# A change to a kernel

A Trainium2 kernel in Tile. Each change is traced through the code before it is run; then its result is given, and at the end why.

## The inputs

From the reference program:

~~~python
kernel_name = 'mk_conv_preact_d2_conv_nhwc192_2ff76a'
~~~

The reference program's inputs, by name, type and shape:

~~~text
x: float32 [4, 64, 64, 192]
L0_conv_in_proj_weight: float32 [768, 192]
L0_conv_out_proj_weight: float32 [192, 384]
L0_conv_x_proj_weight: float32 [4, 44, 384]
L0_conv_dt_projs_weight: float32 [4, 384, 12]
L0_conv_dt_projs_bias: float32 [4, 384]
L0_conv_A_logs: float32 [1536, 16]
L0_conv_Ds: float32 [1536]
L0_conv_out_norm_weight: float32 [384]
L0_conv_out_norm_bias: float32 [384]
L1_conv_W_in: float32 [192, 768]
L1_conv_conv_w: float32 [384, 1, 3, 3]
L1_conv_conv_b: float32 [384]
L1_conv_W_x: float32 [384, 44]
L1_conv_W_dt: float32 [12, 384]
L1_conv_b_dt: float32 [384]
L1_conv_A_log: float32 [384, 16]
L1_conv_D_param: float32 [384]
L1_conv_W_out: float32 [384, 192]
L1_conv_gamma: float32 [384]
L1_conv_beta: float32 [384]
~~~

## The kernel

This version passes the check below. Parts that the changes do not touch are left out, as marked.

~~~python
import math
from contextlib import ExitStack
import numpy as np
import concourse.bass as bass
import concourse.tile as tile
from concourse import mybir
from concourse._compat import with_exitstack
F32 = mybir.dt.float32
AF = mybir.ActivationFunctionType
ALU = mybir.AluOpType
NB, HW, CH = 4, 64, 192
L = HW * HW
DI, NS, DR, KD = 384, 16, 12, 4
ND = DI // 128
CB, NC2 = 96, 2
LC = 512
NCH = L // LC
NG = 2
NXD = DR + 2 * NS
NX = 64
NJ = LC // 128
SEG = 128
# ... lines 23 to 30 left out
class Layer:
    def __init__(self, tc, ctx, consts, second, w, scratch, alive=None):
# ... lines 33 to 35 left out
        self.ident, self.group, self.onesm, self.one = consts
        self.xg_dram, self.bc_pool = scratch
        self.n_xp = 1 if second else KD
        wp = ctx.enter_context(tc.tile_pool(name=f"w{second:d}", bufs=1))
# ... lines 40 to 43 left out
        self.w_xp = load("w_xp", [128, ND, self.n_xp, NXD])
        self.w_dt = load("w_dt", [DR, self.n_xp, DI])
        self.b_dt = load("b_dt", [128, self.n_xp, ND])
        self.gamma = load("gamma", [128, ND])
        self.beta = load("beta", [128, ND])
# ... lines 49 to 55 left out
        self.dsum = wp.tile([128, ND], F32, name=f"dsum_{second:d}")
# ... lines 57 to 64 left out
        self.ln_eps = wp.tile([128, 1], F32, name=f"ln_eps_{second:d}")
# ... lines 66 to 70 left out
    def run(self, src, dst):
        tc = self.tc
        with tc.tile_pool(name="u", bufs=1) as pu:
            self.u = pu.tile([128, ND, L], F32, name="u")
            self.project(src)
            with tc.tile_pool(name="y", bufs=1) as py:
                self.y = py.tile([128, ND, L], F32, name="y")
                self.scans()
                self.finish(src, dst)
# ... lines 80 to 91 left out
                xl = pl.tile([128, LC // 128, CH], F32, name="xl")
                nc.sync.dma_start(xl, src[t * LC : (t + 1) * LC, :].rearrange("(j p) c -> p j c", p=128))
                for i in range(NC2):
                    tp = pt.tile([CB, LC], F32, name="tp")
# ... lines 96 to 99 left out
            mv = ps.tile([CB, NC2, 2], F32, name="mv")
# ... lines 101 to 111 left out
            rs = ps.tile([CB, NC2], F32, name="rs")
# ... lines 113 to 119 left out
            def in_proj(e, t):
                pp = pm.tile([128, LC], F32, name="pp")
                for i in range(NC2):
                    nc.tensor.matmul(
                        pp,
                        w_in[:, i, e * 128 : (e + 1) * 128],
                        xT[:, i, t * LC : (t + 1) * LC],
                        start=(i == 0),
                        stop=(i == NC2 - 1),
                    )
                return pp
# ... lines 131 to 145 left out
                        cp = pm.tile([128, LC], F32, name="pp")
# ... lines 147 to 161 left out
                zg = pl.tile([128, ND, LC], F32, name="zg", bufs=2)
# ... lines 163 to 165 left out
    def scans(self):
        nc, tc, second = self.tc.nc, self.tc, self.second
        with ExitStack() as ctx:
# ... lines 169 to 193 left out
                xp = ps_x.tile([NXD, LC], F32, name="xp")
# ... lines 195 to 200 left out
                rows = self.bc_pool.tile([2 * NS, LC], F32, name="rows")
# ... lines 202 to 247 left out
            ready = prepare(*items[0])
            carry = {}
            for at, (k, c, first) in enumerate(items):
                ws = 0 if second else k
                dt, dtu, cum, rows = ready
                yp = [ps_y.tile([128, LC], F32, name="yp") for _ in range(ND)]
                for g in range(NS // NG):
# ... lines 255 to 266 left out
                    if second:
                        for i in range(NG):
                            n = g * NG + i
                            for d in range(ND):
                                nc.scalar.activation(
# ... lines 272 to 274 left out
                                    bias=self.ln_q,
                                    scale=self.A[:, ws, d, n : n + 1],
# ... lines 277 to 304 left out
                    if g == 1 and at + 1 < len(items):
                        ready = prepare(*items[at + 1])
                for d in range(ND):
                    to = view(self.y[:, d, :], k, c)
                    if k == 0 and not short:
                        nc.vector.scalar_tensor_tensor(
                            to, view(self.u[:, d, :], k, c), self.dsum[:, d : d + 1], fold(yp[d]), ALU.mult, ALU.add
                        )
                    else:
                        nc.vector.tensor_add(to, to, fold(yp[d]))
    def finish(self, src, dst):
        nc, tc = self.tc.nc, self.tc
        with ExitStack() as ctx:
            pool = lambda name, bufs, **k: ctx.enter_context(tc.tile_pool(name=name, bufs=bufs, **k))
            pl, pw = pool("fl", 2), pool("fw", 2)
            pm = pool("fm", 4, space=bass.MemoryType.PSUM)
            po = pool("fo", 4, space=bass.MemoryType.PSUM)
            nj = LC // 128
            w_out = ctx.enter_context(tc.tile_pool(name="fc", bufs=1)).tile([128, ND, CH], F32, name="w_out")
            nc.sync.dma_start(w_out, self.w["w_out"])
            for t in range(NCH):
                pos = lambda a: a[t * LC : (t + 1) * LC, :].rearrange("(j p) c -> p j c", p=128)
                zg = pl.tile([128, ND, LC], F32, name="zg")
                nc.sync.dma_start(zg, self.xg_dram[t])
                xl = pl.tile([128, nj, CH], F32, name="xl")
                nc.sync.dma_start(xl, pos(src))
                yt = self.y[:, :, t * LC : (t + 1) * LC]
                mean = pm.tile([128, LC], F32, name="mean", tag="m")
                for d in range(ND):
                    nc.tensor.matmul(mean, self.onesm, yt[:, d, :], start=(d == 0), stop=(d == ND - 1))
                dif = pw.tile([128, ND, LC], F32, name="dif")
                nc.vector.tensor_sub(dif, yt, bc(mean, 1, ND))
                sq = pw.tile([128, ND, LC], F32, name="sq")
                nc.scalar.activation(sq, dif, AF.Square)
                var = pm.tile([128, LC], F32, name="var", tag="m")
                for d in range(ND):
                    nc.tensor.matmul(var, self.onesm, sq[:, d, :], start=(d == 0), stop=(d == ND - 1))
                rs = pw.tile([128, LC], F32, name="rs")
                nc.scalar.activation(rs, var, AF.Sqrt, bias=self.ln_eps)
                nc.vector.reciprocal(rs, rs)
                nc.vector.tensor_mul(dif, dif, bc(rs, 1, ND))
                for d in range(ND):
                    nc.vector.tensor_scalar(
                        dif[:, d, :], dif[:, d, :], self.gamma[:, d : d + 1], self.beta[:, d : d + 1], ALU.mult, ALU.add
                    )
                nc.vector.tensor_mul(dif, dif, zg)
                ot = pw.tile([128, nj, CH], F32, name="ot")
                for j in range(nj):
                    op = po.tile([128, CH], F32, name="op")
                    for d in range(ND):
                        nc.tensor.matmul(
                            op,
                            dif[:, d, j * 128 : (j + 1) * 128],
                            w_out[:, d, :],
                            start=(d == 0),
                            stop=(d == ND - 1),
                        )
                    nc.vector.tensor_add(ot[:, j, :], op, xl[:, j, :])
                nc.sync.dma_start(pos(dst), ot)
class FirstLayer:
    def __init__(self, tc, ctx, consts, w, gate, dram):
        nc = tc.nc
# ... lines 367 to 373 stand in the diff
            nc.sync.dma_start(t, w[name])
            return t
        self.w_xp = load("w_xq2", [128, ND, 2, 2 * NX])
        self.w_dt = load("w_dtb", [DR + 1, KD, DI])
        self.gamma = load("gamma", [128, ND])
        self.beta = load("beta", [128, ND])
        self.A = load("A_log", [128, KD, ND, NS])
        nc.scalar.activation(self.A, self.A, AF.Exp)
        nc.vector.tensor_scalar_mul(self.A, self.A, -1.0)
        self.xbias = load("x_bias2", [2 * NX, 1])
        self.ln_eps = wp.tile([128, 1], F32, name="ln_eps_f")
# ... lines 385 to 398 stand in the diff
        stats = ps.tile([CB, NC2, NCH, nc.vector.BN_STATS_DIM], F32, name="stats")
        for t in range(NCH):
            xl = pl.tile([128, LC // 128, CH], F32, name="xl")
            nc.sync.dma_start(xl, src[t * LC : (t + 1) * LC, :].rearrange("(j p) c -> p j c", p=128))
            for i in range(NC2):
                tp = pt.tile([CB, LC], F32, name="tp")
                for j in range(LC // 128):
                    nc.tensor.transpose(tp[:, j * 128 : (j + 1) * 128], xl[:, j, i * CB : (i + 1) * CB], self.ident)
                nc.scalar.copy(xT[:, i, t * LC : (t + 1) * LC], tp)
                nc.vector.bn_stats(stats[:, i, t, :], tp)
        mv = ps.tile([CB, NC2, 2], F32, name="mv")
        for i in range(NC2):
            nc.vector.bn_aggr(mv[:, i, :], stats[:, i].rearrange("p t s -> p (t s)"))
        g1 = pt.tile([CB, 2 * NC2], F32, name="g1", tag="tp")
        nc.tensor.matmul(g1, self.group, mv.rearrange("p i s -> p (i s)"), start=True, stop=True)
        gs = ps.tile([CB, NC2, 2], F32, name="gs")
        nc.vector.tensor_copy(gs.rearrange("p i s -> p (i s)"), g1)
        dm = ps.tile([CB, NC2], F32, name="dm")
        nc.vector.tensor_sub(dm, mv[:, :, 0], gs[:, :, 0])
        nc.vector.tensor_mul(dm, dm, dm)
        g2 = pt.tile([CB, NC2], F32, name="g2", tag="tp")
        nc.tensor.matmul(g2, self.group, dm, start=True, stop=True)
        rs = ps.tile([CB, NC2], F32, name="rs")
        nc.vector.tensor_add(rs, gs[:, :, 1], g2)
        nc.scalar.activation(rs, rs, AF.Sqrt, bias=self.gn_eps[:CB])
        nc.vector.reciprocal(rs, rs)
        for i in range(NC2):
            nc.vector.tensor_scalar_mul(w_in[:, i, :], w_in[:, i, :], rs[:, i : i + 1])
        bp = pt.tile([128, 2 * ND], F32, name="bp", tag="tp")
        for e in range(2 * ND):
            for i in range(NC2):
                nc.tensor.matmul(
                    bp[:, e : e + 1],
                    w_in[:, i, e * 128 : (e + 1) * 128],
                    gs[:, i, 0:1],
                    start=(i == 0),
                    stop=(i == NC2 - 1),
                )
        nc.vector.tensor_scalar_mul(self.bias, bp, -1.0)
    def in_proj(self, pp, e, t):
        for i in range(NC2):
            self.tc.nc.tensor.matmul(
                pp,
                self.w_in[:, i, e * 128 : (e + 1) * 128],
                self.xT[:, i, t * LC : (t + 1) * LC],
                start=(i == 0),
# ... lines 445 to 501 stand in the diff
            pool = lambda name, bufs, **k: ctx.enter_context(tc.tile_pool(name=name, bufs=bufs, **k))
            p1, p2, p3, p7 = pool("b1", 1), pool("b2", 2), pool("b3", 3), pool("b7", 7)
            pk = pool("ca", 2)
            ps_y = pool("psy", 1, space=bass.MemoryType.PSUM)
            ps_x = pool("psx", 3, space=bass.MemoryType.PSUM)
            ps_m = pool("psm", 2, space=bass.MemoryType.PSUM)
            ident = self.ident
            n8 = LC // HW
            def along(ap, k):
                return ap if k < 2 else ap[:, ::-1]
            def last(ap, k):
                return ap[..., LC - 1 : LC] if k < 2 else ap[..., 0:1]
            def rows(tile_, dram, k, c):
                if k % 2 == 0:
                    return [(tile_, dram[c * LC : (c + 1) * LC, :].rearrange("(j p) e -> p j e", p=128))]
                v = dram.rearrange("(h w) e -> w h e", w=HW)[c * n8 : (c + 1) * n8]
                v = v.rearrange("(j s) h e -> s h j e", s=2)
                return [(tile_[s * HW : (s + 1) * HW], v[s]) for s in range(2)]
            def load(name, dram, k, c):
                t = p1.tile([128, NJ, DI], F32, name=name)
                for to, of in rows(t, dram, k, c):
                    nc.sync.dma_start(to, of)
                return t
            class Item:
                def __init__(self, k, c):
                    self.k, self.c = k, c
                    self.yold = None
                    r0 = k // 2 * NX
                    self.rows = xp_dram[k % 2][r0 : r0 + NX, c * LC : (c + 1) * LC]
                    self.dp = [None] * ND
                    self.first = c == (0 if k < 2 else NCH - 1)
                def load_rows(self):
                    self.xd = p2.tile([NX, LC], F32, name="xd")
                    nc.sync.dma_start(self.xd, self.rows)
                def turn_b(self):
                    self.bp = ps_m.tile([128, NJ, NS], F32, name="bp", tag="m")
                    for j in range(NJ):
                        part = self.xd[32:48, j * 128 : (j + 1) * 128]
                        nc.tensor.transpose(self.bp[:, j, :], part, ident[32:48, 32:48])
# ... lines 541 to 551 left out
                def exp(self):
                    nc.scalar.activation(self.e, self.e, AF.Exp, scale=-1.0)
                def plus(self):
                    self.wl = p1.tile([128, ND, LC], F32, name="wl")
                    nc.gpsimd.tensor_scalar(self.wl, self.e, 1.0, 1.0, ALU.add, ALU.mult)
                def minus(self):
                    self.dt = p2.tile([128, ND, LC], F32, name="dt")
                    nc.gpsimd.tensor_scalar(self.dt, self.wl, -1.0, 1.0, ALU.add, ALU.mult)
                def log(self):
                    nc.scalar.activation(self.wl, self.wl, AF.Ln)
                def rest(self):
                    nc.gpsimd.tensor_tensor(self.e, self.e, self.dt, ALU.subtract)
                def total(self):
                    nc.gpsimd.tensor_tensor(self.e, self.e, self.wl, ALU.add)
# ... lines 566 to 571 left out
                def turn(self, b):
# ... lines 573 to 575 left out
                    self.tp[b] = ps_m.tile([128, LC], F32, name="tp", tag="m")
# ... lines 577 to 581 left out
                def times_u(self, b):
                    part = slice(b * LC, (b + 1) * LC)
# ... lines 584 to 586 left out
                def steps(self):
# ... lines 588 to 599 left out
            w_dt, uT_dram, xp_dram = self.w_dt, self.uT_dram, self.xp_dram
# ... lines 601 to 605 left out
            flat = [(it, n) for it in items for n in range(NS)]
            N = len(flat)
# ... lines 608 to 617 left out
            def decay(g):
                it, n = flat[g]
                as_[g] = p3.tile([128, ND, LC], F32, name="a")
                for d in range(ND):
                    scale = self.A[:, it.k, d, n : n + 1]
# ... lines 623 to 665 left out
            def end_y(it, b):
                if b == 0:
                    it.yt = p1.tile([128, NJ, DI], F32, name="yt")
# ... lines 669 to 677 left out
                    zs[t] = p1.tile([128, ND, LC], F32, name="zg")
# ... lines 679 to 681 left out
            with tc.manual_schedule(engines={nc.tensor.engine, nc.scalar.engine, nc.vector.engine, nc.gpsimd.engine}):
                tc.keep_in_program_order(nc.scalar.preload_act_table_set("natural_log_exp_and_others"))
                plan = {}
                for i, it in enumerate(items):
                    for ahead, n, engine, f in it.steps():
                        if i < ahead:
                            f()
                        else:
                            plan.setdefault((i - ahead) * NS + n, []).append((engine, f))
                for t in range(NCH):
                    for e in range(ND):
                        plan.setdefault(t * NS + 13 + e, []).append(("pe", lambda t=t, e=e: gate_in(t, e)))
                        plan.setdefault(t * NS + 15 + e, []).append(("act", lambda t=t, e=e: gate_out(t, e)))
# ... lines 695 to 698 left out
                items[0].yold = load("yold", self.y_dram, items[0].k, items[0].c)
# ... lines 700 to 705 left out
                LAG = 3
                late = []
                for g in range(N + LAG + 1):
# ... lines 709 to 718 left out
                    adds = [[] for _ in range(ND)]
                    if it is not None:
                        for at, b in (((LAG, 1), 0), ((LAG, 2), 1), ((LAG + 1, 0), 2)):
                            if at[0] == n:
                                adds[at[1]].append((start_y, it, b))
                    ready = [x for x in late if x <= g - LAG and (n > LAG or x // NS < i)][:2]
                    for j, (x, b) in enumerate((x, b) for x in ready for b in range(ND)):
                        adds[j // len(ready)].append((add_y, x, b))
                    late = [x for x in late if x not in ready]
                    for d in range(ND):
                        if g < N:
                            scan(g, d)
                        if d == 1:
                            prepare(g, "dve")
                        if before is not None and (n, d) in ((LAG - 1, 2), (LAG, 0), (LAG, 1)):
                            end_y(before, {2: 0, 0: 1, 1: 2}[d])
                            if (n, d) == (LAG, 1) and it is not None and it.yold is None:
                                it.yold = load("yold", self.y_dram, it.k, it.c)
                        if g + 1 < N:
                            turn_x(g + 1, d)
                        for f, *a in adds[d]:
                            f(*a)
                    if g < N:
                        prepare(g, "pe")
                        c_product(g)
                        late.append(g)
                        prepare(g, "pool")
                        if n == 5 and i + 1 < len(items) and items[i + 1].k % 2 == it.k % 2:
# ... lines 747 to 817 stand in the diff
        if dram is not None:
            shapes = {"dt": [128, ND, LC], "cum": [128, ND, LC], "dtuT": [128, NJ, DI], "bT": [128, NJ, NS]}
            shapes["rows"] = [NS, LC]
            self.dram = {n: dram.tile(shape, F32, name=f"{n}_{name}") for n, shape in shapes.items()}
    def shapes(self):
        nb = self.width // 128
        return {"dt": [128, ND, self.width], "cum": [128, ND, self.width], "dtuT": [128, nb, DI], "bT": [128, nb, NS]}
    def pieces(self, name, t):
        if self.whole is None:
            return [(t, self.dram[name])]
        of, n, r = self.whole.dram[name], self.width // KD, []
        if name in ("dt", "cum"):
            to = t.rearrange("p d (h k w) -> p d h k w", h=2, w=n)
            of = of.rearrange("p d (h k w) -> p d h k w", h=2, w=SEG)
            for d in range(ND):
                for h in range(2):
                    r.append((to[:, d, h], of[:, d, h, :, h * (SEG - n) : h * (SEG - n) + n]))
            return r
        for k in range(KD):
            block, at = divmod(k * n, 128)
            lo = 0 if k < 2 else SEG - n
            r.append((t[at : at + n, block, :], of[lo : lo + n, k, :]))
        return r
    def c_pieces(self, lo, hi, t):
        if self.whole is None:
            return [(t, self.dram["rows"][lo, :])]
        n = self.width // KD
        to = t.rearrange("p (h n k w) -> p h n k w", h=2, n=hi - lo, k=2)
        of = self.whole.dram["rows"][lo:hi, :].rearrange("n (h k w) -> h k n w", h=2, w=SEG)
        at = lambda h: slice(h * (SEG - n), h * (SEG - n) + n)
        return [(to[:, h, :, k, :], of[h, k][:, at(h)]) for h in range(2) for k in range(2)]
def halves(t):
    return t.rearrange("... (h w) -> ... h w", h=2)
def scan_add(nc, to, a, b, first, backward):
    along = (lambda v: v[:, ::-1]) if backward else (lambda v: v)
    nc.vector.tensor_tensor_scan(along(to), along(a), along(b), first, ALU.mult, ALU.add)
class SecondLayer(FirstLayer):
    CLASSES = ((0, 1, 2 * SEG), (1, 4, SEG), (4, 8, SEG // 2), (8, 16, SEG // 4))
    def __init__(self, tc, ctx, consts, w, dram, alive):
        nc = tc.nc
        self.tc, self.w, self.alive, self.dram = tc, w, alive, dram
        self.ident, self.group, self.one = consts
        wp = ctx.enter_context(tc.tile_pool(name="ws", bufs=1))
        def load(name, shape):
            t = wp.tile(shape, F32, name=f"{name}_s")
            nc.sync.dma_start(t, w[name])
            return t
        self.w_xp = load("w_xq", [128, ND, 1, NX])
        self.w_dt = load("w_dtb", [DR + 1, 1, DI])
        self.gamma = load("gamma", [128, ND])
        self.beta = load("beta", [128, ND])
# ... lines 869 to 873 left out
        self.A_half = wp.tile([128, 1, ND, NS], F32, name="A_half_s")
        nc.vector.tensor_scalar_mul(self.A_half, self.A, 0.5)
        self.A_max = wp.tile([128, len(self.CLASSES), ND], F32, name="A_max_s")
        for i, (lo, hi, _) in enumerate(self.CLASSES):
            nc.vector.tensor_reduce(self.A_max[:, i], self.A[:, 0, :, lo:hi], mybir.AxisListType.X, ALU.max)
        self.xbias = load("x_bias", [NX, 1])
        self.ln_eps = wp.tile([128, 1], F32, name="ln_eps_s")
# ... lines 881 to 889 left out
        for at in (0, SEG, 3 * SEG - 1, 4 * SEG - 1):
# ... lines 891 to 896 left out
    def run(self, batches):
        ucs = [self.dram.tile([128, 2, ND, LC], F32, name=f"uc{b}") for b in range(len(batches))]
        self.project([(src, y, gate, uc) for (src, _, y, gate), uc in zip(batches, ucs)])
        chunks = []
        for b in range(len(ucs)):
            main, ext = (Chunk(f"{name}{b}", LC, self.dram) for name in "ME")
            chunks.append([main, ext, Chunk(f"S{b}", LC // 2, whole=main), Chunk(f"Q{b}", LC // 4, whole=main)])
        self.prepare(ucs, chunks)
        self.scans(chunks, [y for _, _, y, _ in batches])
        self.finish(batches)
    def project(self, batches):
        nc, tc = self.tc.nc, self.tc
        with ExitStack() as ctx:
            pool = lambda name, bufs, **k: ctx.enter_context(tc.tile_pool(name=name, bufs=bufs, **k))
            px, pl, ps, pg = pool("xT", 2), pool("ld", 3), pool("st", 2), pool("zg", 1)
            pm = pool("pm", 4, space=bass.MemoryType.PSUM)
            pt = pool("pt", 2, space=bass.MemoryType.PSUM)
            pq = pool("pq", 2, space=bass.MemoryType.PSUM)
            pc, pa, pu = pool("pad", 2), pool("acc", 3), pool("uh", 3)
            rows = LC // HW
            half = NCH // 2
            def normed(src):
                self.xT = px.tile([CB, NC2, L], F32, name="xT")
                self.w_in = ps.tile([CB, NC2, 2 * DI], F32, name="w_in")
                self.bias = ps.tile([128, 2 * ND], F32, name="bias")
                self.norm(src, pl, ps, pt)
                return self.xT, self.w_in, self.bias
            ready = normed(batches[0][0])
            for b, (_, y, gate, uc_dram) in enumerate(batches):
                xT, w_in, bias = ready
                uc = pg.tile([128, 2, ND, LC], F32, name="uc")
                def in_proj(e, t):
                    self.xT, self.w_in = xT, w_in
                    return self.in_proj(pm.tile([128, LC], F32, name="pp"), e, t)
                for e in range(ND):
# ... lines 932 to 936 left out
                    for t in range(NCH):
                        nc.scalar.activation(
# ... lines 939 to 941 left out
                            bias=bias[:, e : e + 1],
# ... lines 943 to 970 left out
                            du = pl.tile([128, NJ, 128], F32, name="du")
# ... lines 972 to 980 left out
                        zg = pl.tile([128, LC], F32, name="zg")
# ... lines 982 to 1000 left out
            def start(uc_dram, r):
                uc = p3.tile([128, ND, LC], F32, name="uc")
                nc.sync.dma_start(uc, uc_dram[:, r])
                xp = ps_x.tile([NX, LC], F32, name="xp")
                for d in range(ND):
                    nc.tensor.matmul(xp, self.w_xp[:, d, 0, :], uc[:, d, :], start=(d == 0), stop=(d == ND - 1))
                xd = p3.tile([NX, LC], F32, name="xd")
                nc.scalar.activation(xd, xp, AF.Identity, bias=self.xbias)
                e = p3.tile([128, ND, LC], F32, name="e")
                for d in range(ND):
                    nc.scalar.activation(e[:, d, :], dt_rows(xd, d), AF.Abs)
                nc.scalar.activation(e, e, AF.Exp, scale=-1.0)
                wl = p2.tile([128, ND, LC], F32, name="wl")
                dt = p3.tile([128, ND, LC], F32, name="dt")
                nc.gpsimd.tensor_scalar(wl, e, 1.0, 1.0, ALU.add, ALU.mult)
                nc.gpsimd.tensor_scalar(dt, wl, -1.0, 1.0, ALU.add, ALU.mult)
                nc.gpsimd.tensor_tensor(e, e, dt, ALU.subtract)
                nc.scalar.activation(wl, wl, AF.Ln)
                nc.gpsimd.tensor_tensor(e, e, wl, ALU.add)
                return uc, xd, e, dt
# ... lines 1021 to 1054 left out
                    tp = ps_t.tile([128, DI], F32, name="tp")
# ... lines 1056 to 1076 left out
    def scans(self, batches, ys):
        nc, tc = self.tc.nc, self.tc
        with ExitStack() as ctx:
# ... lines 1080 to 1085 left out
            LAG = 2
            HALF = LC // 2
# ... lines 1088 to 1092 left out
            N, PER = len(flat), len(flat) // len(batches)
# ... lines 1094 to 1101 left out
            def by_state(g, of, to, func, scale=1.0, bias=0.0):
# ... lines 1103 to 1115 left out
                A = self.A if scale == 1.0 else self.A_half
# ... lines 1117 to 1152 left out
            def scan(g, d):
# ... lines 1154 to 1158 left out
                if it.name[0] == "E":
                    for k in range(KD):
                        part = slice(k * SEG, (k + 1) * SEG)
                        scan_add(nc, h[:, d, part], a[:, d, part], x[:, part], ends[b][:, d, k : k + 1], k >= 2)
                    return
                for k in range(2):
                    part = slice(k * HALF, (k + 1) * HALF)
# ... lines 1166 to 1178 left out
            def add_y(g, b):
                it, states, _ = flat[g]
                w = it.width // KD
                for q in range(b * NJ, (b + 1) * NJ):
                    k, d = divmod(q, ND)
                    rows = slice(0, w) if k < 2 else slice(SEG - w, SEG)
                    for i in range(len(states)):
                        at = k // 2 * HALF + i * 2 * w + k % 2 * w
# ... lines 1187 to 1206 left out
            def end_y(b):
                y = p1.tile([128, NJ, DI], F32, name="ytm")
                for i in range(ND):
                    to = y.rearrange("p j e -> p (j e)")[:, i * LC : (i + 1) * LC]
# ... lines 1211 to 1223 left out
            def store_next():
                to, of = stores.pop(0)
                nc.gpsimd.dma_start(to, of, accum_op=ALU.add)
            with tc.manual_schedule(engines={nc.tensor.engine, nc.scalar.engine, nc.vector.engine, nc.gpsimd.engine}):
                tc.keep_in_program_order(nc.scalar.preload_act_table_set("exp_and_others"))
                for it in batches[0]:
# ... lines 1230 to 1239 left out
                for g in range(N + LAG + 1):
                    b, n = divmod(g, PER)
                    for at, i in ((4, 0), (6, 2), (7, 1), (8, 3)):
                        if n == at and b + 1 < len(batches):
                            load(batches[b + 1][i])
# ... lines 1245 to 1247 left out
                    for q in (g + 1, g + 2):
                        if q < N and (q - g == 2) == (len(flat[q][1]) == 4):
                            weight(q)
                            decay(q)
                    if n == 3 and 0 < b < len(batches):
                        start_y()
                    ready = [g - LAG] if LAG <= g < N + LAG else []
                    if n == LAG and b > 0:
                        ready = []
                    elif n == 3 and b > 0:
                        ready = [g - 3, g - 2]
                    for d in range(ND):
# ... lines 1260 to 1265 left out
                        for q in ready:
                            (ext_y if flat[q][0].name[0] == "E" else add_y)(q, d)
                    if g < N:
                        c_product(g)
                    if n == LAG and b > 0:
                        end_y(b - 1)
                while stores:
                    store_next()
@with_exitstack
def two_layer_vmamba(ctx: ExitStack, tc, x, out, ident, group, w0, w1):
    nc = tc.nc
    cp = ctx.enter_context(tc.tile_pool(name="const", bufs=1))
    dr = ctx.enter_context(tc.tile_pool(name="dram", bufs=1, space=bass.MemoryType.DRAM))
    bc_pool = ctx.enter_context(tc.tile_pool(name="rows", bufs=4, space=bass.MemoryType.DRAM))
    ident_t = cp.tile([128, 128], F32, name="ident")
    nc.sync.dma_start(ident_t, ident)
    group_t = cp.tile([CB, CB], F32, name="group")
    nc.sync.dma_start(group_t, group)
    onesm = cp.tile([128, 128], F32, name="onesm")
    nc.vector.memset(onesm, 1.0 / DI)
    one = cp.tile([128, 1], F32, name="one")
    nc.vector.memset(one, 1.0)
# ... lines 1288 to 1305 stand in the diff
    with tc.tile_pool(name="alive", bufs=1, space=bass.MemoryType.PSUM) as pa:
        row = pa.tile([1, 128], F32, name="row")
        nc.tensor.transpose(row, alive, ident_t)
        top = cp.tile([1, 1], F32, name="top_all")
        nc.vector.tensor_reduce(top, row, mybir.AxisListType.X, ALU.max)
        nc.vector.tensor_scalar(top, top, ALL_ZERO, None, ALU.is_gt)
        nc.vector.tensor_copy(flag, top)
    more = nc.values_load(flag, min_val=0, max_val=1, skip_runtime_bounds_check_because="it is 0 or 1")
    with tc.If(more > 0):
        with ExitStack() as c2:
            layer = Layer(tc, c2, consts, True, w1, (gate, bc_pool))
            for b in range(NB):
                layer.run(mid[b], out[b])
def _arrays(i):
    c = lambda a: np.ascontiguousarray(a)
    a = {name: np.asarray(v) for name, v in i.items()}
    order = list(range(DR)) + [DR + t * NS + n for n in range(NS) for t in range(2)]
    chan = lambda v: c(v.reshape(ND, 128).T)
    def layer(p, w_in, xp, w_dt, b_dt, a_log, d, w_out, gamma, beta):
        k = xp.shape[0]
        return {
            f"{p}w_in": c(w_in.reshape(NC2, CB, 2 * DI).transpose(1, 0, 2)),
            f"{p}w_xp": c(xp[:, order, :].reshape(k, NXD, ND, 128).transpose(3, 2, 0, 1)),
# ... lines 1329 to 1332 left out
            f"{p}w_out": c(w_out.reshape(ND, 128, CH).transpose(1, 0, 2)),
            f"{p}gamma": chan(gamma),
            f"{p}beta": chan(beta),
        }
    f, s = (lambda n: a["L0_conv_" + n]), (lambda n: a["L1_conv_" + n])
    r = {
        "x": c(a["x"].reshape(NB, L, CH)),
        "ident": np.eye(128, dtype=np.float32),
        "group": np.kron(np.eye(CB // 6), np.full((6, 6), 1 / 6)).astype(np.float32),
    }
    r |= layer(
# ... lines 1344 to 1346 left out
    r |= layer(
        "w1_", s("W_in"), s("W_x").T[None], s("W_dt").T[None], s("b_dt")[None],
        s("A_log"), s("D_param"), s("W_out"), s("gamma"), s("beta"),
    )
    xp = np.zeros((KD, NX, DI), np.float32)
    x0 = f("x_proj_weight")
    xp[:, :DR], xp[:, 32:48], xp[:, 48:] = x0[:, :DR], x0[:, DR : DR + NS], x0[:, DR + NS :]
    pairs = np.stack([np.concatenate([xp[i], xp[i + 2]]) for i in range(2)])
    r["w0_w_xq2"] = c(pairs.reshape(2, 2 * NX, ND, 128).transpose(3, 2, 0, 1))
    one = np.zeros((NX, 1), np.float32)
    one[DR] = 1
    r["w0_x_bias2"] = np.concatenate([one, one])
# ... lines 1359 to 1361 left out
    xp = np.zeros((NX, DI), np.float32)
    x1 = s("W_x").T
    xp[:DR], xp[32:48], xp[48:] = x1[:DR], x1[DR : DR + NS], x1[DR + NS :]
    r["w1_w_xq"] = c(xp.reshape(1, NX, ND, 128).transpose(3, 2, 0, 1))
    r["w1_x_bias"] = one
# ... lines 1367 to 1372 left out
def kernel(**inputs):
# ... lines 1374 to 1382 left out
    w0, w1 = ({n[3:]: v for n, v in aps.items() if n.startswith(p)} for p in ("w0_", "w1_"))
# ... lines 1384 to 1387 left out
~~~

## The check

Each version is built for the chip and then run in the instruction-level simulator with its race detector on. The run must end, and the outputs must be finite and agree with the reference within bounds. A version can fail by a data race, a semaphore race, a deadlock, NaN or inf, wrong values, a read of memory that it has not written, or a refusal by the build. The simulator fills memory that was never written with NaN and refuses most reads of bytes that still belong to an earlier tile. Tile gives a tile its slot at its first write; tiles of one tag take their slots in the order in which the code first writes them, while other ready work may be reordered; a deadlock over slots is found when the kernel is built.

## Change 1, to the kernel above

~~~diff
--- before.py
+++ after.py
@@ -367,7 +367,7 @@
         self.tc, self.w = tc, w
         self.ident, self.group, self.one = consts
         self.gate = gate
-        self.uT_dram, self.y_dram, self.xp_dram = dram
+        self.uT_dram, self.ys, self.xp_dram = dram
         wp = ctx.enter_context(tc.tile_pool(name="wf", bufs=1))
         def load(name, shape):
             t = wp.tile(shape, F32, name=f"{name}_f")
@@ -385,14 +385,35 @@
         nc.vector.memset(self.ln_eps, 1e-6)
         self.gn_eps = wp.tile([128, 1], F32, name="gn_eps_f")
         nc.vector.memset(self.gn_eps, GN_EPS)
-    def run(self, src, dst):
+    def run(self, srcs, dsts):
         with self.tc.tile_pool(name="xT", bufs=1) as px:
             self.xT = px.tile([CB, NC2, L], F32, name="xT")
             self.w_in = px.tile([CB, NC2, 2 * DI], F32, name="w_in")
             self.bias = px.tile([128, 2 * ND], F32, name="bias")
-            self.project(src)
-            self.scans()
-        self.finish([(src, dst, self.y_dram, self.gate)])
+            for b in range(len(srcs) + 1):
+                self.between([(srcs[b - 1], dsts[b - 1], self.ys[b - 1], self.gate)] if b else [], srcs[b : b + 1], b)
+                if b < len(srcs):
+                    self.y_dram = self.ys[b]
+                    self.scans()
+    def between(self, done, todo, b):
+        tc = self.tc
+        with ExitStack() as ctx:
+            pool = lambda name, bufs, **k: ctx.enter_context(tc.tile_pool(name=name, bufs=bufs, **k))
+            psum = lambda name, bufs: pool(name, bufs, space=bass.MemoryType.PSUM)
+            steps = []
+            if done:
+                few = 4 if todo else 10
+                sbuf = pool("fy", few), pool("fz", few), pool("fl", 3), pool("fs", 2), pool("fw", 2)
+                banks = (2, 2) if todo else (4, 4)
+                steps.append(self.finish_steps(done, sbuf, (psum("fm", banks[0]), psum("fo", banks[1])), pool("fc", 1)))
+            if todo:
+                banks = (2, 2) if done else (3, 4)
+                pm, pt = psum("pm", banks[0]), psum("pt", banks[1])
+                steps.append(self.project_steps(todo[0], self.ys[b], pool("ld", 2 if done else 3), pool("st", 1), pm, pt))
+            while steps:
+                for g in list(steps):
+                    if next(g, None) is None:
+                        steps.remove(g)
     def norm(self, src, pl, ps, pt):
         nc, xT, w_in = self.tc.nc, self.xT, self.w_in
         nc.sync.dma_start(w_in, self.w["w_in"])
@@ -445,57 +466,53 @@
                 stop=(i == NC2 - 1),
             )
         return pp
-    def project(self, src):
-        nc, tc = self.tc.nc, self.tc
-        with ExitStack() as ctx:
-            pool = lambda name, bufs, **k: ctx.enter_context(tc.tile_pool(name=name, bufs=bufs, **k))
-            pl, ps = pool("ld", 3), pool("st", 1)
-            pm = pool("pm", 3, space=bass.MemoryType.PSUM)
-            pt = pool("pt", 2, space=bass.MemoryType.PSUM)
-            pq = pool("pq", 2, space=bass.MemoryType.PSUM)
-            d4 = ps.tile([128, KD, DI], F32, name="d4")
-            nc.sync.dma_start(d4, self.w["D_rows"].partition_broadcast(128))
-            dsum = ps.tile([128, DI], F32, name="dsum")
-            nc.vector.tensor_add(dsum, d4[:, 0, :], d4[:, 1, :])
-            nc.vector.tensor_add(dsum, dsum, d4[:, 2, :])
-            nc.vector.tensor_add(dsum, dsum, d4[:, 3, :])
-            self.norm(src, pl, ps, pt)
-            xw = ps.tile([2 * NX, L], F32, name="xw")
-            rows = LC // HW
-            for t in range(NCH):
-                u = pl.tile([128, ND, LC], F32, name="u")
+    def project_steps(self, src, y, pl, ps, pm, pt):
+        nc = self.tc.nc
+        d4 = ps.tile([128, KD, DI], F32, name="d4")
+        nc.sync.dma_start(d4, self.w["D_rows"].partition_broadcast(128))
+        dsum = ps.tile([128, DI], F32, name="dsum")
+        nc.vector.tensor_add(dsum, d4[:, 0, :], d4[:, 1, :])
+        nc.vector.tensor_add(dsum, dsum, d4[:, 2, :])
+        nc.vector.tensor_add(dsum, dsum, d4[:, 3, :])
+        self.norm(src, pl, ps, pt)
+        yield True
+        xw = ps.tile([2 * NX, L], F32, name="xw")
+        rows = LC // HW
+        for t in range(NCH):
+            u = pl.tile([128, ND, LC], F32, name="u")
+            for e in range(ND):
+                pp = self.in_proj(pm.tile([128, LC], F32, name="pp"), e, t)
+                nc.scalar.activation(u[:, e, :], pp, AF.Identity, bias=self.bias[:, e : e + 1])
+            ut = pl.tile([128, NJ, DI], F32, name="ut")
+            du = pl.tile([128, NJ, DI], F32, name="du")
+            for j in range(NJ):
+                q = pt.tile([128, DI], F32, name="q", tag="tp")
                 for e in range(ND):
-                    pp = self.in_proj(pm.tile([128, LC], F32, name="pp"), e, t)
-                    nc.scalar.activation(u[:, e, :], pp, AF.Identity, bias=self.bias[:, e : e + 1])
-                ut = pl.tile([128, NJ, DI], F32, name="ut")
-                du = pl.tile([128, NJ, DI], F32, name="du")
-                for j in range(NJ):
-                    q = pq.tile([128, DI], F32, name="q")
-                    for e in range(ND):
-                        nc.tensor.transpose(
-                            q[:, e * 128 : (e + 1) * 128], u[:, e, j * 128 : (j + 1) * 128], self.ident
-                        )
-                    nc.scalar.copy(ut[:, j, :], q)
-                    nc.vector.tensor_mul(du[:, j, :], q, dsum)
-                at = lambda a: a[t * LC : (t + 1) * LC, :].rearrange("(j p) e -> p j e", p=128)
-                nc.sync.dma_start(at(self.uT_dram), ut)
-                nc.sync.dma_start(at(self.y_dram), du)
-                for by_col in range(2):
-                    xp = pm.tile([2 * NX, LC], F32, name="xp", tag="pp")
-                    for d in range(ND):
-                        nc.tensor.matmul(
-                            xp, self.w_xp[:, d, by_col, :], u[:, d, :], start=(d == 0), stop=(d == ND - 1)
-                        )
-                    if by_col:
-                        to = xw.rearrange("p (w h) -> p h w", h=HW)[:, t * rows : (t + 1) * rows, :]
-                        of = xp.rearrange("p (h w) -> p h w", w=HW)
-                        nc.vector.tensor_scalar(to, of, self.xbias, None, ALU.add)
-                    else:
-                        xh = pl.tile([2 * NX, LC], F32, name="xh")
-                        nc.vector.tensor_scalar(xh, xp, self.xbias, None, ALU.add)
-                        nc.sync.dma_start(self.xp_dram[0][:, t * LC : (t + 1) * LC], xh)
-            for c in range(NCH):
-                nc.sync.dma_start(self.xp_dram[1][:, c * LC : (c + 1) * LC], xw[:, c * LC : (c + 1) * LC])
+                    nc.tensor.transpose(
+                        q[:, e * 128 : (e + 1) * 128], u[:, e, j * 128 : (j + 1) * 128], self.ident
+                    )
+                nc.scalar.copy(ut[:, j, :], q)
+                nc.vector.tensor_mul(du[:, j, :], q, dsum)
+            at = lambda a: a[t * LC : (t + 1) * LC, :].rearrange("(j p) e -> p j e", p=128)
+            nc.sync.dma_start(at(self.uT_dram), ut)
+            nc.sync.dma_start(at(y), du)
+            for by_col in range(2):
+                xp = pm.tile([2 * NX, LC], F32, name="xp", tag="pp")
+                for d in range(ND):
+                    nc.tensor.matmul(
+                        xp, self.w_xp[:, d, by_col, :], u[:, d, :], start=(d == 0), stop=(d == ND - 1)
+                    )
+                if by_col:
+                    to = xw.rearrange("p (w h) -> p h w", h=HW)[:, t * rows : (t + 1) * rows, :]
+                    of = xp.rearrange("p (h w) -> p h w", w=HW)
+                    nc.vector.tensor_scalar(to, of, self.xbias, None, ALU.add)
+                else:
+                    xh = pl.tile([2 * NX, LC], F32, name="xh")
+                    nc.vector.tensor_scalar(xh, xp, self.xbias, None, ALU.add)
+                    nc.sync.dma_start(self.xp_dram[0][:, t * LC : (t + 1) * LC], xh)
+            yield True
+        for c in range(NCH):
+            nc.sync.dma_start(self.xp_dram[1][:, c * LC : (c + 1) * LC], xw[:, c * LC : (c + 1) * LC])
     def scans(self):
         nc, tc = self.tc.nc, self.tc
         with ExitStack() as ctx:
@@ -747,71 +764,87 @@
                             q = items[i + 1]
                             q.yold = load("yold", self.y_dram, q.k, q.c)
     def finish(self, batches):
-        nc, tc = self.tc.nc, self.tc
         with ExitStack() as ctx:
-            pool = lambda name, bufs, **k: ctx.enter_context(tc.tile_pool(name=name, bufs=bufs, **k))
-            py, pz, pl, ps, pw = pool("fy", 10), pool("fz", 10), pool("fl", 3), pool("fs", 2), pool("fw", 3)
-            pm = pool("fm", 4, space=bass.MemoryType.PSUM)
-            po = pool("fo", 4, space=bass.MemoryType.PSUM)
-            w_out = ctx.enter_context(tc.tile_pool(name="fc", bufs=1)).tile([128, ND, CH], F32, name="w_out")
-            nc.sync.dma_start(w_out, self.w["w_out"])
-            pos = lambda a, t: a[t * LC : (t + 1) * LC, :].rearrange("(j p) c -> p j c", p=128)
-            def start(y, gate):
-                yts, zgs = [], []
-                for t in range(NCH):
-                    yt = py.tile([128, NJ, DI], F32, name="yt")
-                    nc.sync.dma_start(yt, pos(y, t))
-                    yts.append(yt)
-                    zg = pz.tile([128, ND, LC], F32, name="zg")
-                    nc.sync.dma_start(zg, gate[t])
-                    nc.scalar.activation(zg, zg, AF.Silu)
-                    zgs.append(zg)
-                for lo, hi in ((0, 2), (2, NCH)):
-                    n = (hi - lo) * NJ
-                    mv = ps.tile([128, n, 2], F32, name=f"mv{lo}")
-                    for t in range(lo, hi):
-                        st = pw.tile([128, NJ, nc.vector.BN_STATS_DIM], F32, name="st")
-                        for j in range(NJ):
-                            nc.vector.bn_stats(st[:, j, :], yts[t][:, j, :])
-                            nc.vector.bn_aggr(mv[:, (t - lo) * NJ + j, :], st[:, j, :])
-                    rs = ps.tile([128, n], F32, name=f"rs{lo}")
-                    nc.scalar.activation(rs, mv[:, :, 1], AF.Sqrt, bias=self.ln_eps)
-                    nc.vector.reciprocal(rs, rs)
-                    for t in range(lo, hi):
-                        for j in range(NJ):
-                            i = (t - lo) * NJ + j
-                            part = yts[t][:, j, :]
-                            nc.gpsimd.tensor_scalar(part, part, mv[:, i, 0:1], rs[:, i : i + 1], ALU.subtract, ALU.mult)
-                return yts, zgs
-            ready = start(batches[0][2], batches[0][3])
-            for b, (src, dst, _, _) in enumerate(batches):
-                yts, zgs = ready
-                for t in range(NCH):
-                    yt, zg = yts[t], zgs[t]
-                    xl = pl.tile([128, NJ, CH], F32, name="xl")
-                    nc.sync.dma_start(xl, pos(src, t))
-                    v = pw.tile([128, ND, LC], F32, name="v")
-                    for d in range(ND):
-                        vp = pm.tile([128, LC], F32, name="vp")
-                        for j in range(NJ):
-                            nc.tensor.transpose(
-                                vp[:, j * 128 : (j + 1) * 128], yt[:, j, d * 128 : (d + 1) * 128], self.ident
-                            )
-                        nc.scalar.activation(
-                            v[:, d, :], vp, AF.Identity, bias=self.beta[:, d : d + 1], scale=self.gamma[:, d : d + 1]
-                        )
-                    nc.vector.tensor_mul(v, v, zg)
-                    ot = pw.tile([128, NJ, CH], F32, name="ot")
+            pool = lambda name, bufs, **k: ctx.enter_context(self.tc.tile_pool(name=name, bufs=bufs, **k))
+            sbuf = pool("fy", 10), pool("fz", 10), pool("fl", 3), pool("fs", 2), pool("fw", 3)
+            banks = [pool(name, 4, space=bass.MemoryType.PSUM) for name in ("fm", "fo")]
+            for _ in self.finish_steps(batches, sbuf, banks, pool("fc", 1)):
+                pass
+    def finish_steps(self, batches, sbuf, banks, pc):
+        nc = self.tc.nc
+        py, pz, pl, ps, pw = sbuf
+        pm, po = banks
+        w_out = pc.tile([128, ND, CH], F32, name="w_out")
+        nc.sync.dma_start(w_out, self.w["w_out"])
+        pos = lambda a, t: a[t * LC : (t + 1) * LC, :].rearrange("(j p) c -> p j c", p=128)
+        def start(y, gate):
+            r = []
+            for t in range(NCH):
+                yt = py.tile([128, NJ, DI], F32, name="yt")
+                nc.sync.dma_start(yt, pos(y, t))
+                zg = pz.tile([128, ND, LC], F32, name="zg")
+                nc.sync.dma_start(zg, gate[t])
+                nc.scalar.activation(zg, zg, AF.Silu)
+                r.append([yt, zg])
+            for lo, hi in ((0, 2), (2, NCH)):
+                n = (hi - lo) * NJ
+                mv = ps.tile([128, n, 2], F32, name=f"mv{lo}")
+                for t in range(lo, hi):
+                    st = pw.tile([128, NJ, nc.vector.BN_STATS_DIM], F32, name="st")
                     for j in range(NJ):
-                        op = po.tile([128, CH], F32, name="op")
-                        for d in range(ND):
-                            nc.tensor.matmul(
-                                op, v[:, d, j * 128 : (j + 1) * 128], w_out[:, d, :], start=(d == 0), stop=(d == ND - 1)
-                            )
-                        nc.vector.tensor_add(ot[:, j, :], op, xl[:, j, :])
-                    nc.sync.dma_start(pos(dst, t), ot)
-                    if t == NCH // 2 and b + 1 < len(batches):
-                        ready = start(batches[b + 1][2], batches[b + 1][3])
+                        nc.vector.bn_stats(st[:, j, :], r[t][0][:, j, :])
+                        nc.vector.bn_aggr(mv[:, (t - lo) * NJ + j, :], st[:, j, :])
+                rs = ps.tile([128, n], F32, name=f"rs{lo}")
+                nc.scalar.activation(rs, mv[:, :, 1], AF.Sqrt, bias=self.ln_eps)
+                nc.vector.reciprocal(rs, rs)
+                off = ps.tile([128, n], F32, name=f"off{lo}")
+                nc.vector.scalar_tensor_tensor(off, mv[:, :, 0], -1.0, rs, ALU.mult, ALU.mult)
+                for t in range(lo, hi):
+                    part = slice((t - lo) * NJ, (t - lo + 1) * NJ)
+                    r[t] += [rs[:, part], off[:, part]]
+            return r
+        def gated(yt, zg, rs, off):
+            for j in range(NJ):
+                part = yt[:, j, :]
+                nc.scalar.activation(part, part, AF.Identity, scale=rs[:, j : j + 1], bias=off[:, j : j + 1])
+            v = pw.tile([128, ND, LC], F32, name="v")
+            for d in range(ND):
+                vp = pm.tile([128, LC], F32, name="vp")
+                for j in range(NJ):
+                    nc.tensor.transpose(
+                        vp[:, j * 128 : (j + 1) * 128], yt[:, j, d * 128 : (d + 1) * 128], self.ident
+                    )
+                nc.scalar.activation(
+                    v[:, d, :], vp, AF.Identity, bias=self.beta[:, d : d + 1], scale=self.gamma[:, d : d + 1]
+                )
+            nc.vector.tensor_mul(v, v, zg)
+            return v
+        def out(src, dst, t, v):
+            xl = pl.tile([128, NJ, CH], F32, name="xl")
+            nc.sync.dma_start(xl, pos(src, t))
+            ot = pw.tile([128, NJ, CH], F32, name="ot")
+            for j in range(NJ):
+                op = po.tile([128, CH], F32, name="op")
+                for d in range(ND):
+                    nc.tensor.matmul(
+                        op, v[:, d, j * 128 : (j + 1) * 128], w_out[:, d, :], start=(d == 0), stop=(d == ND - 1)
+                    )
+                nc.vector.tensor_add(ot[:, j, :], op, xl[:, j, :])
+            nc.sync.dma_start(pos(dst, t), ot)
+        flat = [(b, t) for b in range(len(batches)) for t in range(NCH)]
+        ready = {0: start(*batches[0][2:])}
+        yield True
+        v = gated(*ready[0][0])
+        for i, (b, t) in enumerate(flat):
+            if t == NCH // 2 and b + 1 < len(batches):
+                ready[b + 1] = start(*batches[b + 1][2:])
+            more = None
+            if i + 1 < len(flat):
+                b1, t1 = flat[i + 1]
+                more = gated(*ready[b1][t1])
+            out(batches[b][0], batches[b][1], t, v)
+            v = more
+            yield True
 class Chunk:
     def __init__(self, name, width, dram=None, whole=None):
         self.name, self.width, self.whole = name, width, whole
@@ -1288,18 +1321,16 @@
     mid = [dr.tile([L, CH], F32, name=f"mid{b}") for b in range(NB)]
     gate = dr.tile([NCH, 128, ND, LC], F32, name="gate")
     consts = (ident_t, group_t, onesm, one)
-    y = dr.tile([L, DI], F32, name="y")
+    ys = [dr.tile([L, DI], F32, name=f"y{b}") for b in range(NB)]
     with ExitStack() as c0:
         uT = dr.tile([L, DI], F32, name="uT")
         xp = [dr.tile([2 * NX, L], F32, name=f"xp{i}") for i in range(2)]
-        layer = FirstLayer(tc, c0, (ident_t, group_t, one), w0, gate, (uT, y, xp))
-        for b in range(NB):
-            layer.run(x[b], mid[b])
+        layer = FirstLayer(tc, c0, (ident_t, group_t, one), w0, gate, (uT, ys, xp))
+        layer.run([x[b] for b in range(NB)], mid)
     alive = cp.tile([128, 1], F32, name="alive")
     nc.vector.memset(alive, -3.0e38)
     with ExitStack() as c1:
         gates = [gate] + [dr.tile([NCH, 128, ND, LC], F32, name=f"gate{b}") for b in range(1, NB)]
-        ys = [y] + [dr.tile([L, DI], F32, name=f"y{b}") for b in range(1, NB)]
         layer = SecondLayer(tc, c1, (ident_t, group_t, one), w1, dr, alive)
         layer.run([(mid[b], out[b], ys[b], gates[b]) for b in range(NB)])
     flag = cp.tile([1, 1], mybir.dt.int32, name="flag")
~~~

### Trace

1. Hunks in order.
 - `FirstLayer.__init__`: `dram` now unpacks to `self.uT_dram, self.ys, self.xp_dram`.
 - `run(self, srcs, dsts)`: the pool `xT` spans all batches. For b = 0..4 it calls `between(...)`, and for b < 4 it sets `self.y_dram` and calls `scans()`.
 - `between`: builds pools fy, fz, fl, fs, fw, fm, fo, fc for finishing b-1, and ld, st, pm, pt for projecting b, then steps the two generators in turn.
 - `project` becomes `project_steps`. Tile `q` moves to tag `tp` in pt, y becomes an argument, and it yields after `norm` and after each t.
 - `finish` becomes a wrapper over `finish_steps`. Normalisation moves from GpSimd to `nc.scalar.activation` with a new `off` tile, and `gated` runs one t ahead of `out`.
 - Top level: `ys` is made up front, and `layer.run` is called once.

2. New names. `self.y_dram` is read in `scans` by `load("yold", self.y_dram, ...)`. It is set by `self.y_dram = self.ys[b]` just before `self.scans()`. Batch b's y is written by `nc.sync.dma_start(at(y), du)` with `y = self.ys[b]`. SecondLayer receives `ys[b]` in its batch tuples and never uses `self.ys`. `batches[0][2:]` gives (y, gate), matching `start(y, gate)`. The names resolve.

3. The generator loop. `next(g, None) is None` removes a generator once it is exhausted, and all yields are True. `project_steps` yields 1 + 8 times and its tail (the `xp_dram[1]` stores) runs on the tenth call. `finish_steps` yields 1 + 8 times. Both drain before the ExitStack closes.

4. PSUM banks. Middle b: fm 2 (vp), fo 2 (op), pm 2 (pp, with xp on tag pp), pt 2 (tp, q, g1, g2 and bp, all on tag tp). Each tile is at most 512 fp32, one bank, so the sum is 8 of 8. b = 0: 3 + 4 = 7. b = 4: 4 + 4 = 8. The count fits.

5. SBUF per partition for a middle b.
 - xT pool: 2·4096·4 = 32768, plus w_in 6144, plus bias, about 39.0 KB.
 - Layer weights: 3072 + 6144 + 768 and small tiles, about 10.1 KB. Constants: about 1.5 KB.
 - fy 4·6144 = 24576 and fz 4·6144 = 24576.
 - fl 3·3072 = 9216. fw 2·(96 + 6144 + 3072), about 18.6 KB. fc 2304. fs about 1.0 KB.
 - ld 2·(3072 + 3·6144 + 2048) = 47104.
 - st: d4 6144 + dsum 1536 + xw 16384 and small tiles, about 24.6 KB.
 The sum is about 203 thousand bytes against about 213 thousand (208 KiB usable by the Trainium skill's SBUF page). It fits with nearly 10 thousand to spare.

6. New operands. `nc.vector.scalar_tensor_tensor(off, mv[:, :, 0], -1.0, rs, ALU.mult, ALU.mult)` gives -mean·rs over SBUF inputs that both start at partition 0. `activation(part, part, AF.Identity, scale=rs, bias=off)` computes rs·x - mean·rs, the same value as the subtract and multiply before it. ScalarE takes [128,1] scale and bias operands. The algebra agrees.

7. Slots in fy, by hand. Question: how many `yt` tiles live together, against how many slots? NCH = 4096/512 = 8. `start` runs `for t in range(NCH): yt = py.tile(...)`, so 8 tiles of one tag are first written per call. At b = 0 `done` is empty. At b = 1 both lists are non-empty, so `few = 4 if todo else 10` gives 4 slots to fy and 4 to fz.
 - First trips: yt0..yt3 take slots 0..3.
 - yt4 needs a release. yt0's last reader is the transposes in `gated(*ready[0][0])`, which need rs0 and off0. Those come from `mv0`, covering t = 0, 1 only, whose stats are available. zg0 is loaded. So gated(0) can run and release yt0 if the scheduler brings it forward, and yt4 takes that slot. Likewise gated(1) frees yt1 for yt5.
 - yt6 needs one of yt2..yt5 released. Each of those is last read in its `gated(t)`, which reads `rs[:, part], off[:, part]` of the second group.

8. What the second group needs. The split is `for lo, hi in ((0, 2), (2, NCH))`, so group two covers t = 2..7 with n = 24. `nc.scalar.activation(rs, mv[:, :, 1], AF.Sqrt, bias=self.ln_eps)` reads all 24 entries of mv, including those from `bn_aggr(mv[:, (t - lo) * NJ + j, :], ...)` for t = 6 and t = 7. Those need `bn_stats` on yt6 and yt7, which need their DMA loads and so their slots.
 The chain is: load yt6 → a slot from yt2..yt5 → gated(2..5) → rs of group two → bn_aggr for t = 6 → load yt6. It closes on itself.

9. Can reordering open it? The group needs six tiles (2..7) live together, since each is read again by its normalising activation after rs. Four slots cannot hold six, in any order. Interleaving with `project_steps` changes nothing, since no projection step frees an fy slot. The `yield True` after `start` does not release anything either.

10. Is the same true of fz? zg tiles are consumed by `nc.vector.tensor_mul(v, v, zg)` in gated(t). zg4 waits for gated(0) and zg6 for gated(2), which itself hangs on rs. The silu of zg6 feeds no statistics, so fz alone makes no cycle; it is stuck behind fy.

11. Passing counts compared. The old `finish` had fy 10 and fz 10 against 8 tiles, so all were resident. The new `finish` wrapper for SecondLayer keeps 10. At t = 4 of a batch it starts the next one: 2 spare slots plus 5 from gated tiles 0..4 give 7, and the eighth waits for gated(5) of the old batch, which depends on nothing new. That path closes, as does b = 4 with 10 slots.

12. Shared DRAM. `gate` is read by finish b-1 (`nc.sync.dma_start(zg, gate[t])`) and rewritten during scans(b), which is traced later. `uT` and `xp` are rewritten by project(b) after scans(b-1). These are tiles with tracked accesses, so the write-after-read pairs get waits. The xT and w_in rewrites in `norm` follow scans(b-1) in the same way.

13. Weighing. Names, shapes, algebra, PSUM and SBUF totals hold. The fy pool in `between` for b = 1, 2, 3 demands six simultaneously live tiles from four slots, on every schedule. The expected result is a slot deadlock reported when the kernel is built, before any value is computed.

Verdict before the run: it deadlocks (chance of passing: 3 in 100).

### Result

The version deadlocked.

~~~text
DeadlockException: Deadlock detected!
Tile yt_25758 (needed by I-25759, InstDMACopy from kernel.py::784) is waiting for a slot of tag 'yt' (without tag= or offset=, a tile's tag is its name) of pool 'fy' (bufs=4); all of that tag's slots are held by yt_25738, yt_25743, yt_25748, yt_25753.
Tile zg_25760 (needed by I-25761, InstDMACopy from kernel.py::786) is waiting for a slot of tag 'zg' (without tag= or offset=, a tile's tag is its name) of pool 'fz' (bufs=4); all of that tag's slots are held by zg_25740, zg_25745, zg_25750, zg_25755.
Tile xl_26574 (needed by I-26575, InstDMACopy from kernel.py::824) is waiting for a slot of tag 'xl' (without tag= or offset=, a tile's tag is its name) of pool 'fl' (bufs=3); all of that tag's slots are held by xl_26271, xl_26372, xl_26473.
If the tiles on a line above must be live at the same time, raise bufs= for their tag or give some of them another tag.
  line 1415, in kernel: with tile.TileContext(nc) as tc:
~~~

## Trying a fix

Steps 8 and 9 found it: the yt line, pool fy with bufs=4, fits tiles 2..5 held and yt_25758 as the seventh. Step 5's total leaves no room for two more slots as the pools stand, so this patch shrinks the statistics groups to at most four tiles.

~~~diff
--- before.py
+++ after.py
@@ -787,5 +787,5 @@
                 nc.scalar.activation(zg, zg, AF.Silu)
                 r.append([yt, zg])
-            for lo, hi in ((0, 2), (2, NCH)):
+            for lo, hi in ((t, t + 2) for t in range(0, NCH, 2)):
                 n = (hi - lo) * NJ
                 mv = ps.tile([128, n, 2], F32, name=f"mv{lo}")
~~~

Each Sqrt now waits for two tiles, so every pair gets normalised and releases its yt and zg slots before later pairs load; four slots hold two pairs. The fs tiles total the same: four groups of 128 bytes against 128 plus 384, doubled. NCH is 8, so the pairs cover all tiles. The remaining risk is a fault the deadlock hid, mainly in the ordering between the joined phases. Chance of passing: 85 in 100.

The patched version passed the check.

The run confirms that pairs fit four slots; it was not run on a chip. The patch cures the fault for the check and keeps the phases joined. It gives up the joint Sqrt over six tiles: four Sqrt per batch replace two, in SecondLayer's `finish` too. Six `fy` slots, paid for elsewhere in SBUF, would also meet the count, but that was not run. "before later pairs load" is false: tiles 2 and 3 can load while tiles 0 and 1 hold their slots.

## Why change 1 failed

A tile that feeds a joint statistic and is read again after it keeps its slot at least until the statistic is ready. One Sqrt reads all 24 entries of `mv` for the group `(2, NCH)`, and `gated` then reads each tile again, so the tag needs one slot for each of the group's six tiles. That rule comes from the code. Before the change `fy` had ten slots for eight tiles.

On a chip. The build stops while the instructions are being ordered, so no program exists and nothing reaches a chip.

The trace in hindsight. Steps 8 and 9 decided it, and they hold. Counting the numbered tiles and instructions from the first `yt` to the `xl` tiles puts the waiting `xl` at t = 5, with those of t = 2, 3 and 4 held, and the waiting `yt` at t = 6. So the first two tiles had been released, as step 7 allowed, and the stop came where step 8 placed it. The patched version's pass bears out that step 11's cross-batch start and step 12's DRAM accesses pass the check with pairs, though no run tested either alone.

To carry over. When a pool's `bufs` is set or the group behind a joint statistic is chosen, count the tiles of one tag that feed the statistic and are read again after it; the tag needs at least that many slots, unless the statistic is split into smaller groups or some of the tiles are given another tag.
